# A change to a kernel

A Trainium2 kernel in raw Bass. Each change is traced through the code before it is run; then its result is given, and at the end why.

## The inputs

From the reference program:

~~~python
kernel_name = 'mk_decoder_postln_d4_seqx_r8_f91a09'
~~~

The reference program's inputs, by name, type and shape:

~~~text
x: float32 [16, 128, 256]
ctx_2048: float32 [16, 128, 256]
mask_BxS2_bk0: bool [16, 128]
L0_attn_Wq: float32 [256, 256]
L0_attn_Wk: float32 [256, 256]
L0_attn_Wv: float32 [256, 256]
L0_attn_Wo: float32 [256, 256]
L0_ffn_router_w: float32 [256, 16]
L0_ffn_router_b: float32 [16]
L0_ffn_expert_w: float32 [256, 256]
L0_ffn_expert_b: float32 [256]
L1_attn_w_qkvz: float32 [6144, 256]
L1_attn_w_ba: float32 [32, 256]
L1_attn_conv_w: float32 [4096, 4]
L1_attn_dt_bias: float32 [16]
L1_attn_A_log: float32 [16]
L1_attn_norm_weight: float32 [128]
L1_attn_w_out: float32 [256, 2048]
L1_xattn_time_decay: float32 [256]
L1_xattn_time_first: float32 [256]
L1_ffn_gate_w: float32 [16, 256]
L1_ffn_w_gate: float32 [16, 256, 176]
L1_ffn_w_up: float32 [16, 256, 176]
L1_ffn_w_down: float32 [16, 176, 256]
L1_ffn_sw_gate: float32 [256, 352]
L1_ffn_sw_up: float32 [256, 352]
L1_ffn_sw_down: float32 [352, 256]
L2_attn_wq: float32 [2048, 256]
L2_attn_wk: float32 [512, 256]
L2_attn_wv: float32 [512, 256]
L2_attn_wo: float32 [256, 2048]
L2_xattn_W_qkv: float32 [768, 256]
L2_xattn_W_o: float32 [256, 256]
L2_xattn_beta_q: float32 []
L2_xattn_beta_k: float32 []
L2_xattn_gate: float32 []
L2_xattn_log_tau: float32 []
L2_ffn_w_gate_up: float32 [1408, 256]
L2_ffn_w_down: float32 [256, 704]
L3_attn_w_qkv: float32 [256, 768]
L3_attn_b_qkv: float32 [768]
L3_attn_w_out: float32 [256, 256]
L3_attn_b_out: float32 [256]
L3_xattn_Wh: float32 [2, 128, 128]
L3_xattn_wg_w: float32 [256, 256]
L3_xattn_wo_w: float32 [256, 256]
L3_xattn_gn_gamma: float32 [256]
L3_xattn_gn_beta: float32 [256]
L3_ffn_w1: float32 [1024, 256]
L3_ffn_w2: float32 [256, 1024]
~~~

## The kernel

This version passes the check below. Parts that the changes do not touch are left out, as marked.

~~~python
from contextlib import ExitStack
import numpy as np
import concourse.bass as bass
from concourse import mybir
F32 = mybir.dt.float32
BF16 = mybir.dt.bfloat16
U32 = mybir.dt.uint32
I32 = mybir.dt.int32
U8 = mybir.dt.uint8
ALU = mybir.AluOpType
ACT = mybir.ActivationFunctionType
AX = mybir.AxisListType
B, S, D = 16, 128, 256
DC = D // 128
TOK = B * S
GROUP = 4
# ... lines 17 to 19 left out
        self.nc, self.dram = nc, dram
        self.turn_next = True
        def sb(name, shape, dt=F32):
            return ctx.enter_context(nc.sbuf_tensor(name, shape, dt))
        self.x = sb("x_tok", [128, B, D])
        self.xT = sb("x_chan", [128, DC, TOK])
        self.mem = sb("ctx_tok", [128, B, D])
        self.memT = sb("ctx_chan", [128, DC, TOK])
        self.ident = sb("ident", [128, 128])
        self.identb = sb("identb", [128, 128], BF16)
        self.ones = sb("ones", [128, 128])
        self.stats = sb("ln_stats_buf", [128, B, 6])
        self.moments = sb("ln_moments_buf", [128, B, 2])
        self.rstd = sb("ln_rstd_buf", [128, B])
        self.scratch = sb("ln_scratch", [128, 1])
        self.moe_sums = [nc.dram_tensor(f"moe_sums{n}", (TOK + 128, D), F32, kind="Internal").ap() for n in range(2)]
        self.ps = ctx.enter_context(nc.psum_tensor("banks", [128, 8, 512], F32))
class Layer:
# ... lines 38 to 47 left out
    def sb(self, name, shape, dt=F32):
        return self.ctx.enter_context(self.nc.sbuf_tensor(f"{self.name}_{name}", shape, dt))
# ... lines 50 to 52 left out
    def sem_set(self, names):
        return {n: self.sem(n) for n in names.split()}
    def block(self):
        return self.ctx.enter_context(self.nc.Block())
def bc(ap, axis, n):
    ap = ap.unsqueeze(axis)
    return ap.broadcast_to([n if k == axis else m for k, m in enumerate(ap.shape)])
def pe_turn_x(pe, g, ready, turned, turned_out, first=0, stop=None):
    nc = g.nc
    for n in range(first, stop or TURNS) if g.turn_next else ():
        c, t0 = n % DC, n // DC * GROUP
        pe.wait_ge(ready, t0 + GROUP)
# ... lines 65 to 70 left out
def act_turn_x(act, g, turned, turned_out, first=0, stop=None):
    nc = g.nc
    for n in range(first, stop or TURNS) if g.turn_next else ():
        c, t0 = n % DC, n // DC * GROUP
        act.wait_ge(turned, n + 1)
        nc.scalar.activation(g.xT[:, c, t0 * 128:(t0 + GROUP) * 128], g.ps[:, n % 2, :],
                             ACT.Copy).then_inc(turned_out, 1)
TURNS = DC * B // GROUP
def dve_stats(v, g, t, added, ln_stats):
    v.wait_ge(*added)
    g.nc.vector.bn_stats(g.stats[:, t, :], g.x[:, t, :]).then_inc(ln_stats, 1)
def dve_norm(v, g, ln_stats, ln_mean, ln_sqrt, ln_out, have_stats=False):
    nc = g.nc
    for t in range(0 if have_stats else B):
        nc.vector.bn_stats(g.stats[:, t, :], g.x[:, t, :]).then_inc(ln_stats, 1)
    for t in range(B):
        v.wait_ge(ln_stats, t + 1)
        nc.vector.bn_aggr(g.moments[:, t, :], g.stats[:, t, :]).then_inc(ln_mean, 1)
    v.wait_ge(ln_mean, B)
    nc.vector.tensor_scalar(g.rstd[:], g.moments[:, :, 1], 1e-5, None, ALU.add).then_inc(ln_mean, 1)
    v.wait_ge(ln_sqrt, 1)
    nc.vector.reciprocal(g.rstd[:], g.rstd[:]).then_inc(ln_mean, 1)
    v.wait_ge(ln_mean, B + 2)
    for t in range(B):
        nc.vector.tensor_scalar(g.x[:, t, :], g.x[:, t, :], g.moments[:, t, 0:1], g.rstd[:, t:t + 1],
                                ALU.subtract, ALU.mult).then_inc(ln_out, 1)
def act_norm(act, g, ln_mean, ln_sqrt):
    g.nc.scalar.activation(g.scratch[:], g.ones[:, 0:1], ACT.Sqrt)
    act.wait_ge(ln_mean, B + 1)
    g.nc.scalar.activation(g.rstd[:], g.rstd[:], ACT.Sqrt).then_inc(ln_sqrt, 1)
HEADS, HD = 16, 16
PAIR = 2
def per_tile(L, name, shape, dt=F32):
    return [L.sb(f"{name}{t}", shape, dt) for t in range(PAIR)]
def by_head(banks):
# ... lines 106 to 113 stand in the diff
    with Layer(nc, name) as L:
        w = L.sb("w", [128, DC, 3 * D])
        wo = L.sb("wo", [128, DC, D])
        ropes = L.sb("ropes", [128, 2, HD // 2])
        maskb = L.sb("maskb", [128, 4, 128], BF16)
        maskf = L.sb("maskf", [128, 128])
        fill = L.sb("fill", [128, 128])
        bias = L.sb("bias", [128, 4 * D])
        qk = L.sb("qk", [128, 2 * HEADS, 2, HD // 2])
        t1 = L.sb("t1", [128, 2 * HEADS, 2, HD // 2])
        t2 = L.sb("t2", [128, 2 * HEADS, 2, HD // 2])
        rot = L.sb("rot", [128, 2 * HEADS, 32])
        qT = L.sb("qT", [128, 2, 4, 128])
        kT = L.sb("kT", [128, 2, 4, 128])
        vals = L.sb("vals", [128, RING, HEADS, 32])
        sums = L.sb("sums", [128, HEADS])
        wideT = L.sb("wideT", [128, 4, 128])
        o = L.sb("o", [128, HEADS, HD])
        oT = L.sb("oT", [128, DC, 128])
        shifted = L.sb("shifted", [128, HEADS, 128])
        probs = L.sb("probs", [128, HEADS, 128])
        probsT = L.sb("probsT", [128, HEADS, 128])
        rowmax = L.sb("rowmax", [128, HEADS])
        s = L.sem_set("loaded w_loaded wo_loaded xT0_loaded xT1_loaded xT2_loaded xT3_loaded x_loaded ctx_loaded zeroed ones_made mask_made biased qk_proj v_proj qk_out v_out rope_products roped packed qT_out kT_out "
                      "scores filled maxed shifted exped probs_turned probs_out pv wide_out back inverted normed "
                      "o_turned o_out out added ln_stats ln_mean ln_sqrt ln_out x_turned x_turned_out")
        ps = g.ps
        tokens_back = ps[:, 6, :].rearrange("p (h e) -> p h e", e=32)
        block = L.block()
        def half_banks(h):
            return by_head(ps[:, 2 * h:2 * h + 2, :])
        def heads(t, h):
            return t[:, h * HALF_HEADS:(h + 1) * HALF_HEADS, :]
        @block.sync
        def _(sp):
            d = g.dram
            def load_channels(n):
                sp.dma_start(g.xT[:, :, n * 512:(n + 1) * 512], d["xT"][n].rearrange("p (c t) -> p c t", c=DC)).then_inc(s[f"xT{n}_loaded"], 16)
            if rotary:
                load_channels(0)
            sp.dma_start(w[:].rearrange("p c n -> p (c n)"), d[f"{name}_w"]).then_inc(s["w_loaded"], 16)
            if rotary:
                sp.dma_start(g.ident[:], d["ident"]).then_inc(s["loaded"], 16)
                sp.dma_start(ropes[:], d["ropes"]).then_inc(s["loaded"], 16)
            else:
                sp.dma_start(bias[:], d["l3a_bias"].broadcast_to([128, 4 * D])).then_inc(s["loaded"], 16)
                sp.dma_start(fill[:], d["causal_fill"]).then_inc(s["loaded"], 16)
            sp.dma_start(maskf[:], d["causal"]).then_inc(s["loaded"], 16)
# ... lines 162 to 164 left out
            sp.dma_start(wo[:].rearrange("p c n -> p (c n)"), d[f"{name}_wo"]).then_inc(s["wo_loaded"], 16)
# ... lines 166 to 171 left out
        def _(pool):
            nc.gpsimd.memset(rot[:], 0.0).then_inc(s["zeroed"], 1)
            nc.gpsimd.memset(vals[:], 1.0).then_inc(s["ones_made"], 1)
            if rotary:
                nc.gpsimd.memset(g.ones[:], 1.0).then_inc(s["ones_made"], 1)
            else:
                pool.wait_ge(s["loaded"], 48)
                nc.gpsimd.tensor_tensor(g.x[:], g.x[:], bc(bias[:, 3 * D:], 1, B), ALU.add).then_inc(s["biased"], 1)
        @block.scalar
        def _(act):
            A = nc.scalar.activation
            def queries_moved(i):
                if not rotary:
                    return
                act.wait_ge(s["qk_proj"], i + 1)
                if i:
                    act.wait_ge(s["rope_products"], i)
                A(qk[:].rearrange("p h a e -> p (h a e)"), ps[:, 4, :], ACT.Copy).then_inc(s["qk_out"], 1)
            def values_moved(i):
                if not rotary:
                    return
                act.wait_ge(s["v_proj"], i + 1)
                A(vals[:, i % RING, :, 0:HD], ps[:, 5, 0:D].rearrange("p (h e) -> p h e", h=HEADS), ACT.Copy).then_inc(s["v_out"], 1)
# ... lines 195 to 198 left out
            def exps(i, h):
                act.wait_ge(s["shifted"], 2 * i + h + 1)
                A(heads(probs, h), heads(shifted, h), ACT.Exp, scale=HD ** -0.5).then_inc(s["exped"], 1)
            def probs_moved(i, h):
                act.wait_ge(s["probs_turned"], 2 * i + h + 1)
                A(heads(probsT, h), half_banks(h), ACT.Copy).then_inc(s["probs_out"], 1)
            def wide_moved(i):
                act.wait_ge(s["pv"], i + 1)
                A(wideT[:], ps[:, 6, :].rearrange("p (q n) -> p q n", n=128), ACT.Copy).then_inc(s["wide_out"], 1)
            def output_moved(i):
                act.wait_ge(s["o_turned"], i + 1)
                A(oT[:], ps[:, 7, 0:D].rearrange("p (c n) -> p c n", c=DC), ACT.Copy).then_inc(s["o_out"], 1)
# ... lines 211 to 237 left out
        def _(v):
# ... lines 239 to 261 left out
            def normalise(i):
                v.wait_ge(s["back"], i + 1)
                V.reciprocal(sums[:], tokens_back[:, :, HD]).then_inc(s["inverted"], 1)
                v.wait_ge(s["inverted"], i + 1)
                V.tensor_tensor(o[:].rearrange("p (q n) e -> p n q e", n=4), tokens_back[:, :, 0:HD].rearrange("p (n q) e -> p n q e", n=4),
                                bc(sums[:].rearrange("p (n q) -> p n q", n=4), 3, HD), ALU.mult).then_inc(s["normed"], 1)
# ... lines 268 to 274 left out
                V.tensor_tensor(g.x[:, i, :], ps[:, 7, D:2 * D], g.x[:, i, :], ALU.add).then_inc(s["added"], 1)
                dve_stats(v, g, i, (s["added"], i + 1), s["ln_stats"])
            def shift(i, h):
                sc, sh = half_banks(h), heads(shifted, h)
                mx = rowmax[:, h * HALF_HEADS:(h + 1) * HALF_HEADS]
                at = 2 * i + h + 1
                v.wait_ge(s["scores"], i + 1)
                if not rotary:
                    V.tensor_tensor(sh, sc, bc(fill[:], 1, HALF_HEADS), ALU.max).then_inc(s["filled"], 1)
                    v.wait_ge(s["filled"], at)
                    sc = sh
                V.tensor_reduce(mx, sc, AX.X, ALU.max).then_inc(s["maxed"], 1)
                v.wait_ge(s["maxed"], at)
                V.tensor_tensor(sh, sc, bc(mx, 2, 128), ALU.subtract).then_inc(s["shifted"], 1)
            v.wait_ge(s["loaded"], 48)
            if rotary:
                V.tensor_copy(g.identb[:], g.ident[:]).then_inc(s["mask_made"], 1)
            V.tensor_copy(maskb[:], bc(maskf[:], 1, 4)).then_inc(s["mask_made"], 1)
# ... lines 293 to 311 left out
        def _(pe):
            mm_, turn = nc.tensor.matmul, nc.tensor.transpose
# ... lines 314 to 317 left out
            def project_qk(i):
                if rotary and i % 4 == 0:
                    pe.wait_ge(s[f"xT{i // 4}_loaded"], 16)
                if i:
                    pe.wait_ge(s["qT_out"], i)
                project(4, i, 0, 2 * D).then_inc(s["qk_proj"], 1)
            def project_v(i):
                if i:
                    pe.wait_ge(s["kT_out"], i)
                project(5, i, 2 * D, 3 * D).then_inc(s["v_proj"], 1)
# ... lines 328 to 334 left out
            def scores(i):
# ... lines 336 to 341 left out
                for q in range(4):
                    for n in range(4):
                        rows = slice(32 * n, 32 * n + 32)
                        mm = mm_(ps[:, n, q * 128:(q + 1) * 128], qT[rows, i % 2, q, :], kT[rows, i % 2, q, :], start=False, stop=q == 3)
                mm.then_inc(s["scores"], 1)
            def turn_probs(i, h):
                pe.wait_ge(s["exped"], 2 * i + h + 1)
                for k in range(HALF_HEADS):
                    mm = turn(half_banks(h)[:, k, :], heads(probs, h)[:, k, :], g.ident[:])
                mm.then_inc(s["probs_turned"], 1)
            def values(i, h):
# ... lines 353 to 361 left out
            def turn_back(i):
                pe.wait_ge(s["wide_out"], i + 1)
                for q in range(4):
                    mm = turn(ps[:, 6, q * 128:(q + 1) * 128], wideT[:, q, :], g.ident[:])
                mm.then_inc(s["back"], 1)
            def turn_output(i):
# ... lines 368 to 370 left out
                of = o[:].rearrange("p h e -> p (h e)")
# ... lines 372 to 374 left out
            def output(i):
                if i == 0:
                    pe.wait_ge(s["wo_loaded"], 16)
                pe.wait_ge(s["o_out"], i + 1)
                for c in range(DC):
                    mm = mm_(ps[:, 7, D:2 * D], oT[:, c, :], wo[:, c, :], start=c == 0, stop=c == 1)
                mm.then_inc(s["out"], 1)
# ... lines 382 to 418 left out
def layer0_cross(nc, g):
    with Layer(nc, "l0x") as L:
# ... lines 421 to 424 left out
        probs = L.sb("probs", [128, B, 128])
        probsT = L.sb("probsT", [128, B, 128])
        rowmax = L.sb("rowmax", [128, B])
# ... lines 428 to 431 left out
        ps = g.ps
        block = L.block()
        @block.sync
        def _(sp):
            m = g.dram["mask"].rearrange("(a b) k -> a (b k)", a=1)
            sp.dma_start(valid8[:].rearrange("p b k -> p (b k)"), m.broadcast_to([128, B * 128])).then_inc(s["loaded"], 16)
# ... lines 438 to 502 left out
def layer0_ffn(nc, g):
    SEGS = 8
    LONG = TOK // SEGS
    with Layer(nc, "l0f") as L:
# ... lines 507 to 515 left out
        mx = L.sb("mx", [128, B])
# ... lines 517 to 535 left out
        ps = g.ps
        EXPERT_BANKS = (0, 1, 4, 5)
        block = L.block()
# ... lines 539 to 553 left out
        def _(pool):
            nc.gpsimd.memset(zeros[:], 0.0).then_inc(s["zeroed"], 1)
            pool.wait_ge(s["loaded"], 64)
            for n in range(B // 2):
                pool.wait_ge(s["expert_out"], n + 1)
                now = y[:, 2 * n:2 * n + 2, :]
                nc.gpsimd.tensor_tensor(now, now, bc(eb[:], 1, 2), ALU.add).then_inc(s["biased"], 1)
# ... lines 561 to 598 left out
        def _(v):
# ... lines 600 to 631 left out
            def order(n, at):
                for step in (64, 32, 16, 8, 4, 2, 1):
# ... lines 634 to 637 left out
                    at = 1 - at
# ... lines 639 to 641 left out
            at = order(4, 0)
            merge(sort[1 - at][:, 0:2, :], sort[at][:].rearrange("p (n h) k -> p n h k", h=2))
            at = order(2, 1 - at)
# ... lines 645 to 662 left out
            for i in range(B):
                v.wait_ge(s["biased"], i // 2 + 1)
                at = i % 2 * SEGS + i // 2
                V.scalar_tensor_tensor(g.x[:, i, :], y[:, i, :], wt[:, at:at + 1], g.x[:, i, :], ALU.mult, ALU.add).then_inc(s["added"], 1)
# ... lines 667 to 686 left out
KH, VH = 8, 16
# ... lines 688 to 690 left out
ROUNDS = 2 * KH
NB = B // 2
BLK = 16
PITCH = BLK * BLK + BLK
def layer1_delta(nc, g):
    with Layer(nc, "l1a") as L:
        wp = L.sb("wp", [128, DC, 512])
        wz = L.sb("wz", [128, DC, 256])
        wo = L.sb("wo", [128, 2, D])
# ... lines 700 to 710 left out
        rows = g.mem[:, 0:8, :].rearrange("p a n -> p (a n)")
# ... lines 712 to 715 left out
        e, aT, att, al, vt, z, go, oT, uw = (L.sb(n, [128, VH, 128]) for n in "e aT att al vt z go oT uw".split())
# ... lines 717 to 720 left out
        part = L.sb("part", [128, 64])
# ... lines 722 to 736 left out
        ps = g.ps
        INV = 19
        block = L.block()
# ... lines 740 to 750 left out
        def heads(t, half):
            return t[:, half * HALF:(half + 1) * HALF, :]
# ... lines 753 to 897 left out
            def turn_output(h):
                for k in range(HALF):
                    mm = nc.tensor.transpose(slots(h)[:, k, :], go[:, HALF * h + k, :], g.ident[:])
                mm.then_inc(s["o_turned"], 1)
# ... lines 902 to 1254 left out
            def normalise(i, u):
                v.wait_ge(s["norm_in"], 16 * i + 16)
                V.scalar_tensor_tensor(conv[:, u, :], conv[:, u, :], (1.0, 128 ** -0.5)[u], sq[:, u, :], ALU.mult,
                                       ALU.mult).then_inc(s["kq_normed"], 1)
# ... lines 1259 to 1337 left out
                V.tensor_tensor(heads(go, h), heads(go, h), bc(rs[:, HALF * h:HALF * h + HALF], 2, 128), ALU.mult).then_inc(s["normed"], 1)
# ... lines 1339 to 1341 left out
                V.tensor_tensor(t, unit(h).rearrange("p (b n) -> p b n", n=D), t, ALU.add).then_inc(s["added"], 1)
# ... lines 1343 to 1407 left out
                V.tensor_scalar(g.rstd[:, now], g.moments[:, now, 1], 1e-5, None, ALU.add).then_inc(s["ln_mean"], 1)
# ... lines 1409 to 1436 left out
        ps = g.ps
        START = -1.0e38
        QUADS = B // GROUP
        HALF_TOK = TOK // 2
        block = L.block()
# ... lines 1442 to 1551 left out
                V.tensor_tensor(x4, x4, ps[:, 2 + n % QUADS, :].rearrange("p (t e) -> p t e", t=GROUP), ALU.add).then_inc(s["added"], 1)
# ... lines 1553 to 1596 left out
def layer1_moe(nc, g):
    QUADS = B // GROUP
    CHUNKS = (128, 128, SHARED - 256)
    SLOT_HI, SLOT_LO = 8, 16
    RING = 8
    EARLY = 12
# ... lines 1603 to 1617 left out
        mx = L.sb("mx", [128, B])
# ... lines 1619 to 1623 left out
        before = L.sb("before", [128, EXPERTS, B + 1], BF16)
# ... lines 1625 to 1630 left out
        rows = L.sb("rows", [128, SLOT_LO])
        spread = L.sb("spread", [128, SLOT_HI, SLOT_LO])
# ... lines 1633 to 1658 left out
        w_loaded = [L.sem(f"w{n}_loaded") for n in range(4)]
        fetched = [L.sem(f"fetched{e}") for e in range(EXPERTS)]
        y_loaded = [L.sem(f"y{q}_loaded") for q in range(QUADS)]
        ps = g.ps
        block = L.block()
# ... lines 1664 to 1965 left out
            def moments(t0, t1):
                for t in range(t0, t1):
                    v.wait_ge(s["ln_stats"], t + 1)
                    V.bn_aggr(g.moments[:, t, :], g.stats[:, t, :]).then_inc(s["ln_mean"], 1)
                v.wait_ge(s["ln_mean"], t1)
                V.tensor_scalar(g.rstd[:, t0:t1], g.moments[:, t0:t1, 1], 1e-5, None, ALU.add).then_inc(s["ln_var"], 1)
            def normalise(t0, t1, part):
                v.wait_ge(s["ln_sqrt"], part)
                link(V.reciprocal(g.rstd[:, t0:t1], g.rstd[:, t0:t1]))
                for t in range(t0, t1):
                    V.tensor_scalar(g.x[:, t, :], g.x[:, t, :], g.moments[:, t, 0:1], g.rstd[:, t:t + 1],
                                    ALU.subtract, ALU.mult).then_inc(s["ln_out"], 1)
# ... lines 1978 to 2006 left out
KV = 4
def layer2_attention(nc, g):
    with Layer(nc, "l2a") as L:
# ... lines 2010 to 2012 left out
        wo = L.sb("wo", [128, HEADS, D])
        maskf = L.sb("maskf", [128, 128])
        maskb = L.sb("maskb", [128, 4, 128], BF16)
# ... lines 2016 to 2018 left out
        vals = L.sb("vals", [128, KV, 128])
        ready = L.sb("ready", [128, KV, 128])
        oT = L.sb("oT", [128, HEADS, 128])
        rsum = L.sb("rsum", [128, HEADS])
        shifted = L.sb("shifted", [128, HEADS, 128])
        probs = L.sb("probs", [128, HEADS, 128])
        probsT = L.sb("probsT", [128, HEADS, 128])
        rowmax = L.sb("rowmax", [128, HEADS])
# ... lines 2027 to 2030 left out
        ps = g.ps
        HALF_HEADS = HEADS // 2
# ... lines 2033 to 2037 left out
        block = L.block()
        def half_banks(h):
            return by_head(ps[:, 2 * h:2 * h + 2, :])
        def next_banks(h):
            return by_head(ps[:, 4 + 2 * h:6 + 2 * h, :])
        def heads(t, h):
            return t[:, h * HALF_HEADS:(h + 1) * HALF_HEADS, :]
# ... lines 2045 to 2088 left out
            def exps(i, h):
                act.wait_ge(s["shifted"], i * 2 + (h + 1))
                A(heads(probs, h), heads(shifted, h), ACT.Exp, scale=128 ** -0.5).then_inc(s["exped"], 1)
# ... lines 2092 to 2114 left out
        def _(v):
            V = nc.vector
            def shift(i, h):
                mx = rowmax[:, h * HALF_HEADS:(h + 1) * HALF_HEADS]
                v.wait_ge(s["scores"], i * 2 + (h + 1))
                V.tensor_reduce(mx, half_banks(h), AX.X, ALU.max).then_inc(s["maxed"], 1)
                v.wait_ge(s["maxed"], i * 2 + (h + 1))
                V.tensor_tensor(heads(shifted, h), half_banks(h), bc(mx, 2, 128), ALU.subtract).then_inc(s["shifted"], 1)
# ... lines 2123 to 2131 left out
                V.tensor_tensor(heads(probs, h), heads(probs, h), bc(rs, 2, 128), ALU.mult).then_inc(s["normed"], 1)
            def add(i):
                v.wait_ge(s["out"], i + 1)
                V.tensor_tensor(g.x[:, i, :], ps[:, 6, 0:D], g.x[:, i, :], ALU.add).then_inc(s["added"], 1)
                dve_stats(v, g, i, (s["added"], i + 1), s["ln_stats"])
# ... lines 2137 to 2147 left out
            def weight_scales(m):
                wt, part, outs, n = matrices[m]
                k = outs // 128
                scale, data = scales[:, 0, 0:k], staged[:, 0:k * n].rearrange("p (k n) -> p k n", n=n)
# ... lines 2152 to 2162 left out
            def weight_divided(m):
                wt, part, outs, n = matrices[m]
# ... lines 2165 to 2168 left out
            def weight_rounded(m):
                wt, part, outs, n = matrices[m]
# ... lines 2171 to 2180 left out
            V.tensor_copy(maskb[:], bc(maskf[:], 1, 4)).then_inc(s["mask_made"], 1)
# ... lines 2182 to 2189 left out
        def _(pe):
            mm_, turn = nc.tensor.matmul, nc.tensor.transpose
# ... lines 2192 to 2205 left out
            def scores(i, h):
# ... lines 2207 to 2213 left out
            def turn_probs(i, h):
                pe.wait_ge(s["normed"], i * 2 + (h + 1))
                for k in range(HALF_HEADS):
                    mm = turn(half_banks(h)[:, k, :], heads(probs, h)[:, k, :], g.ident[:])
                mm.then_inc(s["probs_turned"], 1)
            def output(i):
                pe.wait_ge(s["o_out"], i * 2 + 2)
                for h in range(HEADS):
                    mm = mm_(ps[:, 6, 0:D], oT[:, h, :], wo[:, h, :], start=h == 0, stop=h == HEADS - 1)
                mm.then_inc(s["out"], 1)
# ... lines 2224 to 2261 left out
CLIP = 54
def layer2_cross(nc, g):
    GROUPS = ((0, 4), (4, 8), (8, 12), (12, 14), (14, 16))
    QUADS = B // GROUP
    EARLY = 14
    with Layer(nc, "l2x") as L:
        wq = L.sb("wq", [128, DC, D])
        wo = L.sb("wo", [128, DC, D])
# ... lines 2270 to 2278 left out
        probs = L.sb("probs", [128, B, 128])
        probsT = L.sb("probsT", [128, B, 128])
        rsum = L.sb("rsum", [128, B])
        oT = L.sb("oT", [128, B, DC, 128])
        s = L.sem_set("knobs_loaded wq_loaded wo_loaded knobs_exp queries q_out coef_made scores sc_out chain maxed exped kept inverted normed "
                      "probs_turned probs_out read o_out out moved ln_stats ln_mean ln_var ln_sqrt ln_out x_turned x_turned_out")
        ps = g.ps
        block = L.block()
        @block.sync
        def _(sp):
            d = g.dram
            sp.dma_start(wq[:].rearrange("p c n -> p (c n)"), d["l2x_wq"]).then_inc(s["wq_loaded"], 16)
            sp.dma_start(knobs[:], d["l2x_knobs"].broadcast_to([128, 4])).then_inc(s["knobs_loaded"], 16)
            sp.dma_start(wo[:].rearrange("p c n -> p (c n)"), d["l2x_wo"]).then_inc(s["wo_loaded"], 16)
        @block.tensor
        def _(pe):
# ... lines 2295 to 2314 left out
            for n, (t0, t1) in enumerate(GROUPS):
# ... lines 2316 to 2331 left out
                for k in range(t0 // 2, t1 // 2):
# ... lines 2333 to 2335 left out
                    for i in (2 * k, 2 * k + 1):
                        now = ps[:, k % 2, i % 2 * D:(i % 2 + 1) * D]
# ... lines 2338 to 2344 left out
        def _(act):
# ... lines 2346 to 2355 left out
            def exps(n):
                t0, t1 = GROUPS[n]
                act.wait_ge(s["maxed"], n + 1)
                for t in range(t0, t1):
                    ins = A(probs[:, t, :], sc[:, t, :], ACT.Exp, bias=negmax[:, t:t + 1])
                ins.then_inc(s["exped"], 1)
            def normed(n):
# ... lines 2363 to 2398 left out
        def _(v):
# ... lines 2400 to 2412 left out
            def select(n):
# ... lines 2414 to 2421 left out
                        V.tensor_scalar(negmax[:, t0:t1], best[:, t0:t1, 0], -1.0, None, ALU.mult).then_inc(s["maxed"], 1)
# ... lines 2423 to 2428 left out
                for t in range(t0, t1):
                    at = CLIP - 1 - 8 * (rounds - 1)
# ... lines 2431 to 2434 left out
            def stats(t0, t1):
                for t in range(t0, t1):
                    dve_stats(v, g, t, (s["moved"], t // 2 + 1), s["ln_stats"])
            def moments(t0, t1):
                for t in range(t0, t1):
                    v.wait_ge(s["ln_stats"], t + 1)
                    V.bn_aggr(g.moments[:, t, :], g.stats[:, t, :]).then_inc(s["ln_mean"], 1)
                v.wait_ge(s["ln_mean"], t1)
                V.tensor_scalar(g.rstd[:, t0:t1], g.moments[:, t0:t1, 1], 1e-5, None, ALU.add).then_inc(s["ln_var"], 1)
            def normalise(t0, t1, part):
                v.wait_ge(s["ln_sqrt"], part)
                link(V.reciprocal(g.rstd[:, t0:t1], g.rstd[:, t0:t1]))
                for t in range(t0, t1):
                    V.tensor_scalar(g.x[:, t, :], g.x[:, t, :], g.moments[:, t, 0:1], g.rstd[:, t:t + 1],
                                    ALU.subtract, ALU.mult).then_inc(s["ln_out"], 1)
# ... lines 2450 to 2459 left out
class Quantised:
    def __init__(self, nc, ctx, name, inner, halves):
        self.name, self.inner, self.up, self.ternary = name, inner, inner * halves, halves == 1
        self.chunks = [min(128, inner - k) for k in range(0, inner, 128)]
        def sb(part, shape, dt=F32):
            return ctx.enter_context(nc.sbuf_tensor(f"{name}_{part}", shape, dt))
# ... lines 2466 to 2469 left out
        self.spread = [nc.dram_tensor(f"{name}_spread{n}", (2, m), F32, kind="Internal").ap() for n, m in ((1, self.up), (2, D))]
# ... lines 2471 to 2474 left out
def quantised_ffn(nc, g, wt):
# ... lines 2476 to 2478 left out
    QUADS = B // GROUP
    EARLY = 12
    with Layer(nc, wt.name) as L:
# ... lines 2482 to 2490 left out
        sh = per_tile(L, "sh", [128, 1])
        rh = per_tile(L, "rh", [128, 1])
        back = per_tile(L, "back", [128, D])
# ... lines 2494 to 2502 left out
        block = L.block()
# ... lines 2504 to 2506 left out
        def _(sp):
            if not g.turn_next:
                for t0, t1 in ((0, 4), (4, 8), (8, 12), (12, 16)):
                    sp.wait_ge(s["ln_out"], t1)
                    sp.dma_start(g.out[t0:t1].rearrange("b s d -> s b d"), g.x[:, t0:t1, :]).then_inc(s["stored"], 16)
                sp.wait_ge(s["stored"], 64)
        @block.gpsimd
        def _(pool):
            P = nc.gpsimd
            P.memset(unround[:], -ROUND).then_inc(s["const"], 1)
            P.memset(toround[:], ROUND).then_inc(s["const"], 1)
            for i in range(B):
                pool.wait_ge(s["back_made"], i + 1)
                P.tensor_tensor(g.x[:, i, :], g.x[:, i, :], back[i % 2][:], ALU.add).then_inc(s["added"], 1)
# ... lines 2521 to 2565 left out
        def _(act):
            A = nc.scalar.activation
            curve = ACT.Gelu_apprx_tanh if ternary else ACT.Silu
            def quad_rounded(q):
                act.wait_ge(s["x_scaled"], q + 1)
                A(xq[:, q * GROUP:(q + 1) * GROUP, :], xs[:, q * GROUP:(q + 1) * GROUP, :], ACT.Identity,
                  bias=unround[:, 0:1]).then_inc(s["xq_done"], 1)
# ... lines 2573 to 2590 left out
            for i in range(B):
# ... lines 2592 to 2604 left out
                if i + 1 == B:
                    act.wait_ge(s["ln_var"], 1)
                    A(g.rstd[:, 0:EARLY], g.rstd[:, 0:EARLY], ACT.Sqrt).then_inc(s["ln_sqrt"], 1)
# ... lines 2608 to 2614 left out
            act.wait_ge(s["ln_var"], 2)
            A(g.rstd[:, EARLY:B], g.rstd[:, EARLY:B], ACT.Sqrt).then_inc(s["ln_sqrt"], 1)
            act_turn_x(act, g, s["x_turned"], s["x_turned_out"], first=DC * 2)
        @block.vector
        def _(v):
# ... lines 2620 to 2636 left out
            def scale_inner(i):
# ... lines 2638 to 2644 left out
                V.tensor_reduce(sh[t][:], h[t][:], AX.X, ALU.max, apply_absolute_value=True).then_inc(s["h_max"], 1)
                v.wait_ge(s["h_max"], i + 1)
                V.tensor_scalar(sh[t][:], sh[t][:], 1.0 / 127.0, low, ALU.mult, ALU.max).then_inc(s["h_scale"], 1)
                v.wait_ge(s["h_scale"], i + 1)
                V.reciprocal(rh[t][:], sh[t][:]).then_inc(s["h_inverse"], 1)
# ... lines 2650 to 2652 left out
            def scale_down(i):
# ... lines 2654 to 2656 left out
                V.scalar_tensor_tensor(back[i % 2][:], down_bank[i % 2], sh[i % 2][:, 0:1], wt.row2[:], ALU.mult, ALU.mult).then_inc(s["back_made"], 1)
            def stats(t):
                dve_stats(v, g, t, (s["added"], t + 1), s["ln_stats"])
            def moments(t0, t1):
                for t in range(t0, t1):
                    v.wait_ge(s["ln_stats"], t + 1)
                    V.bn_aggr(g.moments[:, t, :], g.stats[:, t, :]).then_inc(s["ln_mean"], 1)
                v.wait_ge(s["ln_mean"], t1)
                V.tensor_scalar(g.rstd[:, t0:t1], g.moments[:, t0:t1, 1], 1e-5, None, ALU.add).then_inc(s["ln_var"], 1)
            def invert(t0, t1, part):
                v.wait_ge(s["ln_sqrt"], part)
                link(V.reciprocal(g.rstd[:, t0:t1], g.rstd[:, t0:t1]))
            def normalise(t0, t1):
                for t in range(t0, t1):
                    V.tensor_scalar(g.x[:, t, :], g.x[:, t, :], g.moments[:, t, 0:1], g.rstd[:, t:t + 1],
                                    ALU.subtract, ALU.mult).then_inc(s["ln_out"], 1)
            for q in range(QUADS):
                quad(q)
            scale_up(0)
            scale_up(1)
            for i in range(B):
                scale_inner(i)
                if i + 2 < B:
                    scale_up(i + 2)
                if i >= 1:
                    scale_down(i - 1)
                if i >= 2:
                    stats(i - 2)
                if i == EARLY + 2:
                    moments(0, EARLY)
            invert(0, EARLY, 1)
            normalise(0, GROUP)
            scale_down(B - 1)
            normalise(GROUP, EARLY)
            stats(B - 2)
            stats(B - 1)
            moments(EARLY, B)
# ... lines 2694 to 2699 stand in the diff
        wg = L.sb("wg", [128, DC, D])
        wo = L.sb("wo", [128, DC, D])
        decay = L.sb("decay", [128, RH, 128])
        gb = L.sb("gb", [128, 2, D])
        qT = L.sb("qT", [128, RH, TOK])
        kT = L.sb("kT", [128, RH, TOK])
        vals = L.sb("vals", [128, RH, B, 128])
        att = L.sb("att", [128, RH, 128])
        neg = L.sb("neg", [128, RH, 128])
        o = L.sb("o", [128, B, D])
        rstd = L.sb("rstd", [128, B])
        oT = qT
        s = L.sem_set("loaded proj proj_out vals_made vals_out scores chain read read_out gn gn_sqrt gate "
                      "gated o_turned o_turned_out out added ln_stats ln_mean ln_sqrt ln_out x_turned x_turned_out")
        ps = g.ps
        block = L.block()
        PROJ = [(kT, g.memT, h, t) for h in range(RH) for t in range(4)] + [(qT, g.xT, h, t) for h in range(RH) for t in range(4)]
        @block.sync
        def _(sp):
# ... lines 2719 to 2721 left out
            sp.dma_start(wo[:], d["l3x_wo"].rearrange("(c p) n -> p c n", p=128)).then_inc(s["loaded"], 16)
            sp.dma_start(decay[:], d["retention_decay"]).then_inc(s["loaded"], 16)
            for n, name in enumerate(("l3x_gamma", "l3x_beta")):
                sp.dma_start(gb[:, n, :], d[name].broadcast_to([128, D])).then_inc(s["loaded"], 16)
        @block.tensor
        def _(pe):
# ... lines 2728 to 2745 left out
            mm.then_inc(s["scores"], 1)
# ... lines 2747 to 2761 left out
            for n in range(B // 2):
# ... lines 2763 to 2769 left out
                mm.then_inc(s["o_turned"], 1)
# ... lines 2771 to 2800 left out
        def _(v):
# ... lines 2802 to 2808 left out
            for n in range(RH * 4):
                h, t0 = n // 4, n % 4 * 4
                v.wait_ge(s["vals_made"], n + 1)
                V.tensor_copy(vals[:, h, t0:t0 + 4, :], ps[:, 2 + n % 2, :].rearrange("p (b n) -> p b n", b=4)).then_inc(s["vals_out"], 1)
            v.wait_ge(s["scores"], 1)
# ... lines 2814 to 2824 left out
            V.tensor_scalar(rstd[:], g.moments[:, :, 1], 1e-3, None, ALU.add).then_inc(s["gn"], 1)
# ... lines 2826 to 2838 left out
                V.tensor_tensor(g.x[:, i, :], ps[:, 2 + i // 2 % 2, i % 2 * D:(i % 2 + 1) * D], g.x[:, i, :], ALU.add).then_inc(s["added"], 1)
# ... lines 2840 to 2860 left out
def shape_constants():
# ... lines 2862 to 2873 left out
    c["l1f_consts"] = np.concatenate(places, 1).astype(np.float32)
    c["window"] = np.where((k <= q) & ((k < 4) | (k >= q - 31)), 0.0, NEG).astype(np.float32)
    c["retention_decay"] = decay_masks()
    c["diagonal_floor"] = np.where(q == k, 0.0, NEG).astype(np.float32)
    c["outer_blocks"] = (q // BLK < k // BLK).astype(np.float32)
    c["fold_ident"] = np.tile(np.eye(64, dtype=np.float32), (2, 1))
    same = q % ROUTED == k % ROUTED
    c["expert_same"] = same.astype(np.float32)
    c["expert_ahead"] = (same & (q < k)).astype(np.float32)
    c["segment_pick"] = (q // ROUTED == np.arange(8)[None, :]).astype(np.float32)
    ahead = pos[None, :] > pos[:, None]
    c["causal_fill"] = np.where(ahead, -10000.0 * HD ** 0.5, -3.0e38).astype(np.float32)
    return c
def layouts(a):
    def by_partition(m):
        return m.reshape(DC, 128, -1).transpose(1, 0, 2).reshape(128, -1)
    x, ctx = a["x"], a["ctx_2048"]
    t = {"x": x.transpose(1, 0, 2).reshape(S, -1), "ctx": ctx.transpose(1, 0, 2).reshape(S, -1)}
    t["ctxT"] = by_partition(ctx.reshape(TOK, D).T)
# ... lines 2893 to 2900 stand in the diff
    t["l0f_rw"] = np.pad(a["L0_ffn_router_w"], ((0, 0), (0, 32 - ROUTED)))
    t["L0_ffn_expert_w"] = a["L0_ffn_expert_w"]
    for n in ("L1_xattn_time_first", "L1_xattn_time_decay"):
        t[n] = a[n].reshape(DC, 128).T
    t["l2a_wq"], t["l2a_wk"], t["l2a_wv"], t["l2a_wo"] = (a[f"L2_attn_{n}"].T for n in ("wq", "wk", "wv", "wo"))
    t["l2x_wq"], t["l2x_wo"] = by_partition(a["L2_xattn_W_qkv"][:D].T), by_partition(a["L2_xattn_W_o"].T)
    t["l2x_knobs"] = np.stack([a[f"L2_xattn_{n}"] for n in ("beta_q", "beta_k", "gate", "log_tau")]).reshape(1, 4)
    for name, first, second in (("l2f", "L2_ffn_w_gate_up", "L2_ffn_w_down"), ("l3f", "L3_ffn_w1", "L3_ffn_w2")):
        down = a[second]
        t[f"{name}_w1"], t[f"{name}_w1T"] = a[first].reshape(128, -1), by_partition(a[first].T)
        t[f"{name}_w2"] = down.reshape(128, -1)
        padded = np.pad(down.T, ((0, -down.shape[1] % 128), (0, 0)))
        t[f"{name}_w2T"] = padded.reshape(-1, 128, D).transpose(1, 0, 2).reshape(128, -1)
    t["l3x_wh"], t["l3x_wg"], t["l3x_wo"] = a["L3_xattn_Wh"], a["L3_xattn_wg_w"], a["L3_xattn_wo_w"]
    t["l3x_gamma"], t["l3x_beta"] = a["L3_xattn_gn_gamma"].reshape(1, D), a["L3_xattn_gn_beta"].reshape(1, D)
    heads = a["L1_attn_w_qkvz"].reshape(KH, 6, 128, D)
    w = heads[:, [1, 0, 2, 3, 4, 5]].reshape(KH, 768, DC, 128).transpose(0, 3, 2, 1)
    t["l1a_wp"], t["l1a_wz"] = w[..., :512].reshape(KH, 128, -1), w[..., 512:].reshape(KH, 128, -1)
    ba = a["L1_attn_w_ba"].reshape(KH, 2, 2, D)
# ... lines 2920 to 2934 left out
def kernel(**inputs):
# ... lines 2936 to 2940 left out
    arrays, dram = {}, {}
    for name, a in {**layouts(inputs), **shape_constants()}.items():
# ... lines 2943 to 2945 left out
        dram[name] = nc.dram_tensor(f"in_{name}_dram", a.shape, dt, kind="ExternalInput").ap()
# ... lines 2947 to 2950 left out
~~~

## The check

Each version is built for the chip and then run in the instruction-level simulator with its race detector on. The run must end, and the outputs must be finite and agree with the reference within bounds. A version can fail by a data race, a semaphore race, a deadlock, NaN or inf, wrong values, a read of memory that it has not written, or a refusal by the build. The simulator fills memory that was never written with NaN and refuses most reads of bytes that still belong to an earlier tile.

## Change 1, to the kernel above

~~~diff
--- before.py
+++ after.py
@@ -106,8 +106,6 @@
     return banks.rearrange("p a (b n) -> p (a b) n", b=4)
 def layer0_attention(nc, g):
     narrow_attention(nc, g, "l0a", rotary=True)
-def layer3_attention(nc, g):
-    narrow_attention(nc, g, "l3a", rotary=False)
 def narrow_attention(nc, g, name, rotary):
     HALF_HEADS = HEADS // 2
     RING = 4
@@ -2694,6 +2692,294 @@
             invert(EARLY, B, 2)
             normalise(EARLY, B)
 RH = 2
+def layer3_attention(nc, g):
+    HALF_HEADS = HEADS // 2
+    RING = 4
+    QUADS = B // GROUP
+    EARLY = 12
+    TILES = 8
+    with Layer(nc, "l3a") as L:
+        w = L.sb("w", [128, DC, TILES * 128 + D])
+        wo = L.sb("wo", [128, DC, D])
+        maskb = L.sb("maskb", [128, 4, 128], BF16)
+        maskf = L.sb("maskf", [128, 128])
+        fill = L.sb("fill", [128, 128])
+        bias = L.sb("bias", [128, 2 * D])
+        biasT = L.sb("biasT", [128, TILES])
+        qkT = [L.sb(f"qkT{n}", [128, TILES, GROUP * S]) for n in range(2)]
+        vals = L.sb("vals", [128, RING, HEADS, 32])
+        sums = L.sb("sums", [128, HEADS])
+        wideT = L.sb("wideT", [128, 4, 128])
+        o = L.sb("o", [128, HEADS, HD])
+        oT = L.sb("oT", [128, DC, 128])
+        shifted = L.sb("shifted", [128, HEADS, 128])
+        probs = L.sb("probs", [128, HEADS, 128])
+        probsT = L.sb("probsT", [128, HEADS, 128])
+        rowmax = L.sb("rowmax", [128, HEADS])
+        s = L.sem_set("loaded w_loaded wo_loaded ones_made mask_made biased qk_proj qk_out v_proj v_out "
+                      "scores filled maxed shifted exped probs_turned probs_out pv wide_out back inverted normed "
+                      "o_turned o_out out added ln_stats ln_mean ln_var ln_sqrt ln_inverted ln_out x_turned x_turned_out")
+        ps = g.ps
+        tokens_back = ps[:, 6, :].rearrange("p (h e) -> p h e", e=32)
+        block = L.block()
+        def qk_bank(n):
+            return 4 + n % 2 if n < TILES else 5
+        def half_banks(h):
+            return by_head(ps[:, 2 * h:2 * h + 2, :])
+        def heads(t, h):
+            return t[:, h * HALF_HEADS:(h + 1) * HALF_HEADS, :]
+        @block.sync
+        def _(sp):
+            d = g.dram
+            sp.dma_start(w[:].rearrange("p c n -> p (c n)"), d["l3a_w"]).then_inc(s["w_loaded"], 16)
+            sp.dma_start(biasT[:], d["l3a_biasT"]).then_inc(s["loaded"], 16)
+            sp.dma_start(bias[:], d["l3a_bias"].broadcast_to([128, 2 * D])).then_inc(s["loaded"], 16)
+            sp.dma_start(fill[:], d["causal_fill"]).then_inc(s["loaded"], 16)
+            sp.dma_start(maskf[:], d["causal"]).then_inc(s["loaded"], 16)
+            sp.dma_start(wo[:].rearrange("p c n -> p (c n)"), d["l3a_wo"]).then_inc(s["wo_loaded"], 16)
+        @block.gpsimd
+        def _(pool):
+            nc.gpsimd.memset(vals[:], 1.0).then_inc(s["ones_made"], 1)
+            pool.wait_ge(s["loaded"], 64)
+            nc.gpsimd.tensor_tensor(g.x[:], g.x[:], bc(bias[:, D:], 1, B), ALU.add).then_inc(s["biased"], 1)
+        @block.scalar
+        def _(act):
+            A = nc.scalar.activation
+            def qk_moved(n):
+                act.wait_ge(s["qk_proj"], n + 1)
+                A(qkT[n // TILES % 2][:, n % TILES, :], ps[:, qk_bank(n), :], ACT.Identity, bias=biasT[:, n % TILES:n % TILES + 1]).then_inc(s["qk_out"], 1)
+            def exps(i, h):
+                act.wait_ge(s["shifted"], 2 * i + h + 1)
+                A(heads(probs, h), heads(shifted, h), ACT.Exp, scale=HD ** -0.5).then_inc(s["exped"], 1)
+            def probs_moved(i, n):
+                act.wait_ge(s["probs_turned"], 4 * i + n + 1)
+                A(probsT[:, 4 * n:4 * n + 4, :].rearrange("p q n -> p (q n)"), ps[:, 4, :], ACT.Copy).then_inc(s["probs_out"], 1)
+            def wide_moved(i):
+                act.wait_ge(s["pv"], i + 1)
+                A(wideT[:], ps[:, 6, :].rearrange("p (q n) -> p q n", n=128), ACT.Copy).then_inc(s["wide_out"], 1)
+            def output_moved(i):
+                act.wait_ge(s["o_turned"], i + 1)
+                A(oT[:], ps[:, 7, 0:D].rearrange("p (c n) -> p c n", c=DC), ACT.Copy).then_inc(s["o_out"], 1)
+            act.wait_ge(s["loaded"], 64)
+            for n in range(TILES):
+                qk_moved(n)
+            for i in range(B):
+                more = i + GROUP < B
+                if i:
+                    probs_moved(i - 1, 2)
+                if more:
+                    qk_moved(TILES + 2 * i)
+                if i:
+                    probs_moved(i - 1, 3)
+                if more:
+                    qk_moved(TILES + 2 * i + 1)
+                if i > 1:
+                    output_moved(i - 2)
+                exps(i, 0)
+                if i:
+                    wide_moved(i - 1)
+                probs_moved(i, 0)
+                exps(i, 1)
+                probs_moved(i, 1)
+            probs_moved(B - 1, 2)
+            probs_moved(B - 1, 3)
+            output_moved(B - 2)
+            A(g.scratch[:], g.ones[:, 0:1], ACT.Sqrt)
+            wide_moved(B - 1)
+            act.wait_ge(s["ln_var"], 1)
+            A(g.rstd[:, 0:EARLY], g.rstd[:, 0:EARLY], ACT.Sqrt).then_inc(s["ln_sqrt"], 1)
+            output_moved(B - 1)
+            act_turn_x(act, g, s["x_turned"], s["x_turned_out"], stop=DC * 2)
+            act.wait_ge(s["ln_var"], 2)
+            A(g.rstd[:, EARLY:B], g.rstd[:, EARLY:B], ACT.Sqrt).then_inc(s["ln_sqrt"], 1)
+            act_turn_x(act, g, s["x_turned"], s["x_turned_out"], first=DC * 2)
+        @block.vector
+        def _(v):
+            V = nc.vector
+            def values_moved(i):
+                v.wait_ge(s["v_proj"], i + 1)
+                V.tensor_tensor(vals[:, i % RING, :, 0:HD], ps[:, 7 if i < 3 else 5, 0:D].rearrange("p (h e) -> p h e", h=HEADS),
+                                bias[:, 0:D].rearrange("p (h e) -> p h e", h=HEADS), ALU.add).then_inc(s["v_out"], 1)
+            def normalise(i):
+                v.wait_ge(s["back"], i + 1)
+                V.reciprocal(sums[:], tokens_back[:, :, HD]).then_inc(s["inverted"], 1)
+                v.wait_ge(s["inverted"], i + 1)
+                V.tensor_tensor(o[:].rearrange("p (q n) e -> p n q e", n=4), tokens_back[:, :, 0:HD].rearrange("p (n q) e -> p n q e", n=4),
+                                bc(sums[:].rearrange("p (n q) -> p n q", n=4), 3, HD), ALU.mult).then_inc(s["normed"], 1)
+            def add(i):
+                v.wait_ge(s["out"], i + 1)
+                if i == 0:
+                    v.wait_ge(s["biased"], 1)
+                V.tensor_tensor(g.x[:, i, :], ps[:, 7, D:2 * D], g.x[:, i, :], ALU.add).then_inc(s["added"], 1)
+                dve_stats(v, g, i, (s["added"], i + 1), s["ln_stats"])
+            def fill_future(i, h):
+                v.wait_ge(s["scores"], i + 1)
+                V.tensor_tensor(heads(shifted, h), half_banks(h), bc(fill[:], 1, HALF_HEADS), ALU.max).then_inc(s["filled"], 1)
+            def shift(i, h):
+                mx, sh, at = rowmax[:, h * HALF_HEADS:(h + 1) * HALF_HEADS], heads(shifted, h), 2 * i + h + 1
+                v.wait_ge(s["filled"], at)
+                V.tensor_reduce(mx, sh, AX.X, ALU.max).then_inc(s["maxed"], 1)
+                v.wait_ge(s["maxed"], at)
+                V.tensor_tensor(sh, sh, bc(mx, 2, 128), ALU.subtract).then_inc(s["shifted"], 1)
+            def moments(t0, t1):
+                for t in range(t0, t1):
+                    v.wait_ge(s["ln_stats"], t + 1)
+                    V.bn_aggr(g.moments[:, t, :], g.stats[:, t, :]).then_inc(s["ln_mean"], 1)
+                v.wait_ge(s["ln_mean"], t1)
+                V.tensor_scalar(g.rstd[:, t0:t1], g.moments[:, t0:t1, 1], 1e-5, None, ALU.add).then_inc(s["ln_var"], 1)
+            def invert(t0, t1, part):
+                v.wait_ge(s["ln_sqrt"], part)
+                V.reciprocal(g.rstd[:, t0:t1], g.rstd[:, t0:t1]).then_inc(s["ln_inverted"], 1)
+                v.wait_ge(s["ln_inverted"], part)
+            def layer_norm(t0, t1):
+                for t in range(t0, t1):
+                    V.tensor_scalar(g.x[:, t, :], g.x[:, t, :], g.moments[:, t, 0:1], g.rstd[:, t:t + 1],
+                                    ALU.subtract, ALU.mult).then_inc(s["ln_out"], 1)
+            v.wait_ge(s["loaded"], 64)
+            V.tensor_copy(maskb[:], bc(maskf[:], 1, 4)).then_inc(s["mask_made"], 1)
+            v.wait_ge(s["ones_made"], 1)
+            for i in range(3):
+                values_moved(i)
+            for i in range(B):
+                if i:
+                    v.wait_ge(s["exped"], 2 * i)
+                for h in range(2):
+                    fill_future(i, h)
+                for h in range(2):
+                    shift(i, h)
+                if i:
+                    normalise(i - 1)
+                if 3 <= i + 2 < B:
+                    values_moved(i + 2)
+                if i > 1:
+                    add(i - 2)
+            moments(0, EARLY)
+            add(B - 2)
+            invert(0, EARLY, 1)
+            layer_norm(0, GROUP)
+            normalise(B - 1)
+            layer_norm(GROUP, EARLY)
+            add(B - 1)
+            moments(EARLY, B)
+            invert(EARLY, B, 2)
+            layer_norm(EARLY, B)
+        @block.tensor
+        def _(pe):
+            mm_, turn = nc.tensor.matmul, nc.tensor.transpose
+            def project_qk(n):
+                q, m = n // TILES, n % TILES
+                if n >= 2:
+                    pe.wait_ge(s["qk_out"], n - 1 if n < TILES else n)
+                if n >= TILES and n % 2 == 0:
+                    pe.wait_ge(s["v_out"], max(3, (n - TILES) // 2 + 2))
+                for c in range(DC):
+                    mm = mm_(ps[:, qk_bank(n), :], w[:, c, m * 128:(m + 1) * 128], g.xT[:, c, q * 512:(q + 1) * 512], start=c == 0, stop=c == 1)
+                mm.then_inc(s["qk_proj"], 1)
+            def project_v(i):
+                if i:
+                    pe.wait_ge(s["v_out"], i)
+                if i >= 3:
+                    pe.wait_ge(s["qk_out"], min(TILES + 2 * (i - 1), TILES * QUADS))
+                for c in range(DC):
+                    mm = mm_(ps[:, 7 if i < 3 else 5, 0:D], g.xT[:, c, i * S:(i + 1) * S], w[:, c, TILES * 128:], start=c == 0, stop=c == 1)
+                mm.then_inc(s["v_proj"], 1)
+            def scores(i):
+                if i % GROUP == 0:
+                    pe.wait_ge(s["qk_out"], (i // GROUP + 1) * TILES)
+                if i:
+                    pe.wait_ge(s["filled"], 2 * i)
+                t = qkT[i // GROUP % 2]
+                now = slice(i % GROUP * 128, (i % GROUP + 1) * 128)
+                for n in range(4):
+                    mm_(ps[:, n, :], g.identb[:], maskb[:].rearrange("p h n -> p (h n)"), start=True, stop=False)
+                for q in range(4):
+                    for n in range(4):
+                        rows = slice(32 * n, 32 * n + 32)
+                        mm = mm_(ps[:, n, q * 128:(q + 1) * 128], t[rows, q, now], t[rows, 4 + q, now], start=False, stop=q == 3)
+                mm.then_inc(s["scores"], 1)
+            def turn_probs(i, n):
+                pe.wait_ge(s["exped"], 2 * i + n // 2 + 1)
+                if i or n:
+                    pe.wait_ge(s["probs_out"], 4 * i + n)
+                else:
+                    pe.wait_ge(s["qk_out"], TILES)
+                for q in range(4):
+                    mm = turn(ps[:, 4, q * 128:(q + 1) * 128], probs[:, 4 * n + q, :], g.ident[:])
+                mm.then_inc(s["probs_turned"], 1)
+            def values(i, h):
+                pe.wait_ge(s["probs_out"], 4 * i + 2 * h + 2)
+                if i:
+                    pe.wait_ge(s["normed"], i)
+                for n in (2 * h, 2 * h + 1):
+                    for q in range(4):
+                        mm = mm_(ps[32 * q:32 * q + 32, 6, n * 128:(n + 1) * 128], vals[:, i % RING, 4 * q + n, :], probsT[:, 4 * n + q, :],
+                                 start=True, stop=True)
+                if h == 1:
+                    mm.then_inc(s["pv"], 1)
+            def turn_back(i):
+                pe.wait_ge(s["wide_out"], i + 1)
+                for q in range(4):
+                    mm = turn(ps[:, 6, q * 128:(q + 1) * 128], wideT[:, q, :], g.ident[:])
+                mm.then_inc(s["back"], 1)
+            def turn_output(i):
+                pe.wait_ge(s["normed"], i + 1)
+                if i:
+                    pe.wait_ge(s["added"], i)
+                of = o[:].rearrange("p h e -> p (h e)")
+                for c in range(DC):
+                    mm = turn(ps[:, 7, c * 128:(c + 1) * 128], of[:, c * 128:(c + 1) * 128], g.ident[:])
+                mm.then_inc(s["o_turned"], 1)
+            def output(i):
+                if i == 0:
+                    pe.wait_ge(s["wo_loaded"], 16)
+                pe.wait_ge(s["o_out"], i + 1)
+                for c in range(DC):
+                    mm = mm_(ps[:, 7, D:2 * D], oT[:, c, :], wo[:, c, :], start=c == 0, stop=c == 1)
+                mm.then_inc(s["out"], 1)
+            pe.wait_ge(s["w_loaded"], 16)
+            for n in range(TILES):
+                project_qk(n)
+                if n == 4:
+                    pe.wait_ge(s["loaded"], 64)
+                if n in (4, 5, 6):
+                    project_v(n - 4)
+            pe.wait_ge(s["mask_made"], 1)
+            scores(0)
+            for i in range(B):
+                more = i + GROUP < B
+                if i:
+                    turn_probs(i - 1, 2)
+                if more:
+                    project_qk(TILES + 2 * i)
+                if i:
+                    turn_probs(i - 1, 3)
+                if more:
+                    project_qk(TILES + 2 * i + 1)
+                if i > 1:
+                    turn_output(i - 2)
+                if 3 <= i + 2 < B:
+                    project_v(i + 2)
+                if i:
+                    values(i - 1, 1)
+                if i > 1:
+                    output(i - 2)
+                turn_probs(i, 0)
+                if i:
+                    turn_back(i - 1)
+                if i + 1 < B:
+                    scores(i + 1)
+                turn_probs(i, 1)
+                values(i, 0)
+            turn_probs(B - 1, 2)
+            turn_output(B - 2)
+            turn_probs(B - 1, 3)
+            output(B - 2)
+            values(B - 1, 1)
+            pe_turn_x(pe, g, s["ln_out"], s["x_turned"], s["x_turned_out"], stop=DC)
+            turn_back(B - 1)
+            turn_output(B - 1)
+            output(B - 1)
+            pe_turn_x(pe, g, s["ln_out"], s["x_turned"], s["x_turned_out"], first=DC)
 def layer3_retention(nc, g):
     with Layer(nc, "l3x") as L:
         wh = L.sb("wh", [128, RH, 128])
@@ -2893,8 +3179,11 @@
     t["xT"] = np.stack([by_partition(x[4 * n:4 * n + 4].reshape(4 * S, D).T) for n in range(B // 4)])
     t["l0a_w"] = by_partition(np.concatenate([a[f"L0_attn_{n}"].T for n in ("Wq", "Wk", "Wv")], 1))
     t["l0a_wo"] = by_partition(a["L0_attn_Wo"].T)
-    t["l3a_w"], t["l3a_wo"] = by_partition(a["L3_attn_w_qkv"]), by_partition(a["L3_attn_w_out"])
-    t["l3a_bias"] = np.concatenate([a["L3_attn_b_qkv"], a["L3_attn_b_out"]]).reshape(1, -1)
+    w, b = a["L3_attn_w_qkv"], a["L3_attn_b_qkv"]
+    spread = np.pad(w[:, :2 * D].reshape(D, 2 * HEADS, HD), ((0, 0), (0, 0), (0, 32 - HD))).reshape(D, -1)
+    t["l3a_w"], t["l3a_wo"] = by_partition(np.concatenate([spread, w[:, 2 * D:]], 1)), by_partition(a["L3_attn_w_out"])
+    t["l3a_biasT"] = np.pad(b[:2 * D].reshape(2 * HEADS, HD), ((0, 0), (0, 32 - HD))).reshape(8, 128).T
+    t["l3a_bias"] = np.concatenate([b[2 * D:], a["L3_attn_b_out"]]).reshape(1, -1)
     t["mask"] = a["mask_BxS2_bk0"]
     for n in ("L0_ffn_router_b", "L0_ffn_expert_b"):
         t[n] = a[n].reshape(1, -1)
~~~

### Trace

1. The hunks in order.
   - Hunk 1 deletes the old `layer3_attention`, which called `narrow_attention(..., rotary=False)`.
   - Hunk 2 adds a separate `layer3_attention`. It has buffers `w` [128,2,1280], `bias` [128,512], `biasT` [128,8] and two `qkT` [128,8,512]. Banks 0-3 hold scores, 4 and 5 projections, 4 turned probs, 5 late v, 6 pv, and 7 early v and output. The layer norm is split at 12.
   - Hunk 3 relays `l3a_w`, `l3a_biasT` and `l3a_bias` on the host.

2. Host layouts. `spread` pads 32 heads of 16 columns to 32, giving (256,1024). With v appended it is (256,1280), and `by_partition` gives (128,2560), which matches `w`. `biasT` is (32,32) reshaped to (8,128).T, so (128,8). `l3a_bias` is (1,512) = [v, out], read as `bias[:, 0:D]` and `bias[:, D:]`. Pad channels carry weight 0 and bias 0, so rows 16..31 of each 32-row group are zero and finite.

3. Head indexing. Tile m holds q heads 4m..4m+3 and tile 4+m the k heads. Score bank n, block q takes `t[rows, q, now]` and `t[rows, 4 + q, now]`, so it is head 4q+n. `by_head` puts it at 4n+q. `values` pairs `vals[..., 4 * q + n, :]` with `probsT[:, 4 * n + q, :]`. These agree.

4. First projections. `project_qk(n)` waits `qk_out` n-1 for n of 2..7. Tile 2 needs tile 0 out of bank 4, count 1; tile 7 needs tile 5 out of bank 5, count 6. v 0..2 use bank 7, each behind `v_out` i. All four `loaded` DMAs are awaited as 64, the full sum, so no partial count can satisfy the wait.

5. Does bank 5 collide between late qk and late v? At trip i the PE issues qk 8+2i, qk 9+2i, then v i+2.
   - Trip 0: qk 8 waits `qk_out` 8 (tile 7 moved) and `v_out` 3.
   - Trip 1: qk 10 waits `qk_out` 10; v 3 waits `v_out` 3 and `qk_out` 12, so tiles 10 and 11 are out.
   - Trip 2: qk 12 waits `v_out` 4, so v 3 has been read.
   - Trip 11: qk 30 and 31, then v 13 waits `min(32, 32)`.
   - Trip 13: v 15 waits `v_out` 15 and `qk_out` 32.

   Every reuse follows the reader's increment.

6. `qkT` reuse. Tiles 16..23 go to `qkT[0]` in trips 4..7. Scores 3, its last reader, is issued in PE trip 2, ahead of tile 16. The Trainium skill's TensorE page states that matmuls complete in program order, so `qk_proj` 17 implies that read is finished. Scores 4 is issued in trip 3 after tiles 14 and 15 and waits `qk_out` 16, which ACT reaches in trip 3. Scores 12 waits 32, reached in trip 11.

7. Bank 4. `turn_probs(0, 0)` waits `qk_out` 8, past tile 6's evacuation. Later turns wait `probs_out` 4i+n, which is exactly the preceding copy. `probs_moved` runs in that same order on ACT. `values(i, 0)` waits 4i+2 and `values(i, 1)` waits 4i+4, which covers its two rows of four heads.

8. Is `probs` or `probsT` overwritten early? `exps(i, 0)` follows `probs_moved(i - 1, 3)` on ACT, whose `probs_turned` wait proves the old turns ended. `probs_moved(i, 0)` waits for turn (i,0), issued after `values(i - 1, 0)`. `probs_moved(i, 2)` waits for a turn in trip i+1, after `values(i - 1, 1)` in trip i. No overlap.

9. `shifted` and the score banks. DVE waits `exped` 2i before refilling. `fill_future` is now the only reader of the scores in banks 0-3 and counts to 2i+2; `scores(i + 1)` waits `filled` 2(i+1). The same-engine reads wait `filled` 2i+h+1 and `maxed` 2i+h+1.

10. Bank 6, `vals` and `o`. `values(i, 0)` waits `normed` i, so `normalise(i - 1)` has read the bank. `wide_moved` waits `pv`, placed on the last matmul of half 1. `vals[(i+2)%4]` last served tile i-2; `values(i - 2, 1)` is in PE trip i-1, before `project_v(i + 2)`, whose `v_proj` DVE awaits. `o` is rewritten after `back` i+1, and `turn_output(i - 1)` precedes that turn. The ones column is ordered through DVE's `ones_made` wait and then `v_out`.

11. Bank 7. v 2 is read before DVE enters its loop, and `turn_output(0)` waits `normed` 1, which follows. `turn_output(i)` waits `added` i and `output(i)` waits `o_out` i+1, so ACT and DVE have left the bank before each PE write.

12. Does the steady loop lock? In trip i, ACT needs turn (i-1,2), qk 8+2i, turn (i-1,3), qk 9+2i, then `o_turned` i-1, in the order in which PE issues them. `turn_output(i - 2)` needs `normed` i-1 and `added` i-2, both from DVE trip i-1. `wide_moved(i - 1)` needs `values(i - 1, 1)`, which PE issues before `turn_probs(i, 0)`. DVE's `normalise(i - 1)` comes after `shift`, so ACT is already fed. No cycle.

13. The tail. `moments(0, EARLY)` needs 12 stats and 14 exist. ACT reaches `ln_var` 1 after `wide_moved(15)`, whose `pv` 16 PE posts before its first `pe_turn_x`. That waits `ln_out` 4, from `layer_norm(0, GROUP)`. Then `turn_back(15)` feeds `normalise(15)`, `turn_output(15)` feeds `output_moved(15)`, and `output(15)` feeds `add(15)`. ACT's first four turns (`stop=DC * 2`) need `ln_out` 8 at most, supplied before `add(15)`. `ln_var` 2 follows `moments(12, 16)`. `x_turned` and `x_turned_out` continue across the splits; lines 65 to 70 are left out and decide the PE-side wait there.

14. Operands and `g.x`. Each DVE operation has at most one PSUM input. The Pool add touches SBUF only, and `add(0)` waits `biased`. The Identity bias is a [128,1] SBUF column. Each projection writes 512 fp32, one bank. `identb` and `ident` are written in the first layer and no printed line rewrites them.

15. Space. `qkT` adds 32 KiB and `w` 4 KiB, while qk, t1, t2, rot, qT, kT and half of `bias` leave, about 20 KiB net. The layer is near 84 KiB beside about 66 KiB global. The sizes in `Quantised` are left out, so the total cannot be formed.

16. Weighing. No fault was found. The riskiest access is late v and qk sharing bank 5, closed by `pe.wait_ge(s["qk_out"], min(TILES + 2 * (i - 1), TILES * QUADS))` and the `v_out` wait in `project_qk`. Residual risk lies in unseen space and the turn helper. The forecast is a pass.

Verdict before the run: it passes the check (chance of passing: 88 in 100).

### Result

The version passed the check.

## Why change 1 passed

A near version deadlocked:

~~~text
DeadlockException: Deadlock detected!
simulate(): machine quiescent with 28 timeline(s) still parked — deadlock:
  core 0 I-18085: parked on SemWait { wait: SyncWait { sync_type: semaphore, id: 115, ant_name: Some("l3a_probs_turned"), wait_mode: sem_ge_imm, wait_value: Some(14), wait_reg: None }, receive_overhead_ns: 8 }
  core 0 I-18436: parked on SemWait { wait: SyncWait { sync_type: semaphore, id: 110, ant_name: Some("l3a_scores"), wait_mode: sem_ge_imm, wait_value: Some(5), wait_reg: None }, receive_overhead_ns: 7 }
[cut]
~~~

From that version to this one:

~~~diff
--- before.py
+++ after.py
@@ -2765,12 +2765,13 @@
                 qk_moved(n)
             for i in range(B):
-                more = i + GROUP <= B
+                more = i + GROUP < B
                 if i:
                     probs_moved(i - 1, 2)
-                    if more:
-                        qk_moved(TILES + 2 * (i - 1))
+                if more:
+                    qk_moved(TILES + 2 * i)
+                if i:
                     probs_moved(i - 1, 3)
-                    if more:
-                        qk_moved(TILES + 2 * (i - 1) + 1)
+                if more:
+                    qk_moved(TILES + 2 * i + 1)
                 if i > 1:
                     output_moved(i - 2)
@@ -2871,5 +2872,5 @@
                     pe.wait_ge(s["qk_out"], n - 1 if n < TILES else n)
                 if n >= TILES and n % 2 == 0:
-                    pe.wait_ge(s["v_out"], (n - TILES) // 2 + 3 if n > TILES else 3)
+                    pe.wait_ge(s["v_out"], max(3, (n - TILES) // 2 + 2))
                 for c in range(DC):
                     mm = mm_(ps[:, qk_bank(n), :], w[:, c, m * 128:(m + 1) * 128], g.xT[:, c, q * 512:(q + 1) * 512], start=c == 0, stop=c == 1)
@@ -2879,5 +2880,5 @@
                     pe.wait_ge(s["v_out"], i)
                 if i >= 3:
-                    pe.wait_ge(s["qk_out"], min(TILES + 2 * (i - 2), TILES * QUADS))
+                    pe.wait_ge(s["qk_out"], min(TILES + 2 * (i - 1), TILES * QUADS))
                 for c in range(DC):
                     mm = mm_(ps[:, 7 if i < 3 else 5, 0:D], g.xT[:, c, i * S:(i + 1) * S], w[:, c, TILES * 128:], start=c == 0, stop=c == 1)
@@ -2946,12 +2947,13 @@
             scores(0)
             for i in range(B):
-                more = i + GROUP <= B
+                more = i + GROUP < B
                 if i:
                     turn_probs(i - 1, 2)
-                    if more:
-                        project_qk(TILES + 2 * (i - 1))
+                if more:
+                    project_qk(TILES + 2 * i)
+                if i:
                     turn_probs(i - 1, 3)
-                    if more:
-                        project_qk(TILES + 2 * (i - 1) + 1)
+                if more:
+                    project_qk(TILES + 2 * i + 1)
                 if i > 1:
                     turn_output(i - 2)
~~~

The place most easily broken is the qk supply on the PE's in-order queue. `scores(4)` is issued in trip 3 and waits `qk_out` 16, so tiles 14 and 15 must be projected and moved by then. `project_qk(TILES + 2 * i)` and `project_qk(TILES + 2 * i + 1)` in trip 3 issue exactly those, ahead of the scores; ACT moves them before `probs_moved(3, 0)`.

The near version used `TILES + 2 * (i - 1)` under `if i:`. By trip 3 it had issued only tiles 8 to 13, so `qk_out` could reach 14 and tiles 14 and 15 stood in trip 4, behind the wait for 16. The message fits: `l3a_probs_turned` 14 is `probs_moved(3, 1)`, whose turn comes after `scores(4)`, and `l3a_scores` 5 is `fill_future(4, 0)`. The PE's own wait is in the cut part, so its value is likely 16.

The waits had to move with the tiles. The near `v_out` value for tile 10 was 4; in the new trip 1 that tile precedes v 3, so the wait is now 3. `project_v(3)` now waits `qk_out` 12, so tile 11 has left bank 5.

The deciding rule is from the code: a queue's wait must not need work that stands behind it on the same queue.

On a chip. No chip run of this version is shown, and a pass in the simulator leaves that open.

The trace in hindsight. The forecast was right. Step 6 decided it: tiles 14 and 15 precede scores 4, which waits 16; step 5's counts for bank 5 also hold on recount.

Step 14, "Each projection writes 512 fp32, one bank": `project_v` writes `0:D`, 256 fp32; still inside one bank.

Step 15, "about 20 KiB net": 36 KiB comes in and about 20 KiB leaves, so net growth is about 16 KiB.

Steps 13 and 15 left open the unseen turn-helper lines and the space total; the pass settles both for the build and the simulator.

To carry over. When projections for a later group of tiles are spread over loop trips, count the tiles issued before the first consumer's whole-group wait on the same in-order queue, and shift the shared-bank waits by the same trip.
